# A change to a kernel

A Trainium2 kernel in raw Bass. Each change is traced through the code before it is run; then its result is given, and at the end why.

## The inputs

From the reference program:

~~~python
kernel_name = 'mk_metaformer_d1_conv_nchw128_r2_27ddea'
_drawn_inputs = setup_inputs
def setup_inputs(seed: int=0):
    np.random.seed(seed)
    _w = jnp.asarray
    def _rec_inputs():
        import jax
        import jax.numpy as jnp
        _gk = jax.random.key(seed)
        x = -7.109e-05 + 0.9999 * jax.random.normal(jax.random.fold_in(_gk, 1), (8, 64, 128, 128), jnp.float32)
        return x
    x = _rec_inputs()
    def _L0_conv_setup():
        import jax, jax.numpy as jnp
        import numpy as np
        C = 64
        GROUPS = 8
        EPS = 1e-05
        key = jax.random.key(seed)
        ks = jax.random.split(key, 7)
        x = jax.random.normal(ks[0], (8, C, 128, 128), dtype=jnp.float32)
        gn_w = jax.random.normal(ks[1], (C,), dtype=jnp.float32) * 0.02 + 1.0
        gn_b = jax.random.normal(ks[2], (C,), dtype=jnp.float32) * 0.02
        w1 = jax.random.normal(ks[3], (C, C), dtype=jnp.float32) * (1.0 / np.sqrt(C))
        b1 = jax.random.normal(ks[4], (C,), dtype=jnp.float32) * 0.02
        w2 = jax.random.normal(ks[5], (C, C), dtype=jnp.float32) * (1.0 / np.sqrt(C))
        b2 = jax.random.normal(ks[6], (C,), dtype=jnp.float32) * 0.02
        return {'x': x, 'gn_w': gn_w, 'gn_b': gn_b, 'w1': w1, 'b1': b1, 'w2': w2, 'b2': b2}
    _L0_conv_all = _L0_conv_setup()
    _L0_conv_in = {k: v for k, v in _L0_conv_all.items() if k in ('gn_w', 'gn_b', 'w1', 'b1', 'w2', 'b2')}
    del _L0_conv_all
    def _L0_ffn_setup():
        import jax, jax.numpy as jnp
        import numpy as np
        B, S, D, E, H, O, K = (256, 1024, 64, 32, 256, 64, 8)
        key = jax.random.key(seed)
        k0, k1, k2, k3 = jax.random.split(key, 4)
        x = jax.random.normal(k0, (B, S, D), dtype=jnp.float32)
        gate_w = jax.random.normal(k1, (E, D), dtype=jnp.float32) * (1.0 / np.sqrt(D))
        gate_b = jnp.zeros((E,), dtype=jnp.float32)
        weight1 = jax.random.uniform(k2, (E, D + 1, H), dtype=jnp.float32, minval=-1.0, maxval=1.0) * (1.0 / np.sqrt(D + 1))
        weight2 = jax.random.uniform(k3, (E, H + 1, O), dtype=jnp.float32, minval=-1.0, maxval=1.0) * (1.0 / np.sqrt(H + 1))
        return {'x': x, 'gate_w': gate_w, 'gate_b': gate_b, 'weight1': weight1, 'weight2': weight2}
    _L0_ffn_all = _L0_ffn_setup()
    _L0_ffn_in = {k: v for k, v in _L0_ffn_all.items() if k in ('gate_w', 'gate_b', 'weight1', 'weight2')}
    del _L0_ffn_all
    return {'x': x, 'L0_conv_gn_w': _L0_conv_in['gn_w'], 'L0_conv_gn_b': _L0_conv_in['gn_b'], 'L0_conv_w1': _L0_conv_in['w1'], 'L0_conv_b1': _L0_conv_in['b1'], 'L0_conv_w2': _L0_conv_in['w2'], 'L0_conv_b2': _L0_conv_in['b2'], 'L0_ffn_gate_w': _L0_ffn_in['gate_w'], 'L0_ffn_gate_b': _L0_ffn_in['gate_b'], 'L0_ffn_weight1': _L0_ffn_in['weight1'], 'L0_ffn_weight2': _L0_ffn_in['weight2']}
def setup_inputs(seed=0):
    import zlib
    import numpy as np
    out = dict(_drawn_inputs(seed))
    spreads = {'L0_ffn_gate_b': (0.0, 0.8)}
    factors = {'L0_conv_gn_w': 7.238,
     'L0_conv_gn_b': 8.0,
     'L0_conv_b1': 21.524,
     'L0_conv_b2': 5.331,
     'L0_ffn_gate_w': 8.0,
     'L0_ffn_weight1': 8.0,
     'L0_ffn_weight2': 8.0}
    for name, (base, spread) in spreads.items():
        noise = np.random.default_rng([zlib.crc32(name.encode()), seed]).standard_normal(out[name].shape)
        drawn = base * np.exp(spread * noise) if base else spread * noise
        out[name] = jnp.asarray(drawn.astype(out[name].dtype))
    for name, factor in factors.items():
        out[name] = (out[name] * factor).astype(out[name].dtype)
    return out
~~~

## The kernel

This version passes the check below. Parts that the changes do not touch are left out, as marked.

~~~python
from contextlib import ExitStack
import concourse.bass as bass
from concourse import mybir
F32 = mybir.dt.float32
F32R = mybir.dt.float32r
U32 = mybir.dt.uint32
ALU = mybir.AluOpType
ACT = mybir.ActivationFunctionType
AX = mybir.AxisListType
P = 128
C = 64
HALVES = 2
NB = 8
PIX = 128 * 128
HW = PIX // HALVES
CH = 512
SUB = 256
UN = 2 * CH
NU = HW // UN
NG = NU // 2
NE = 32
K = 8
HID = 256
EPS_C = 1e-6
EPS = 1e-5
GN_GROUP = 8
GATHERS = K * NE // P
ORDER = (0, 1, 5, 2, 3, 6, 4, 7)
SCATTERS = ((0, 0), (1, 0), (0, 1), (1, 1), (5, 0), (2, 0), (5, 1), (2, 1),
            (3, 0), (6, 0), (3, 1), (6, 1), (4, 0), (7, 0), (4, 1), (7, 1))
PIECES = 4
PIECE = HW // 2 // PIECES
RING = 6
CAND = PIECES * K
MRG = 2 * CAND + PIECES
SQC = 3
C_JOBS = {(0, 1): 0, (0, 2): 1, (0, 3): 2, (1, 1): 3, (2, 3): 4, (3, 0): 5, (3, 1): 6, (3, 2): 7}
S_JOBS = {(4, 2): 0, (4, 3): 1, (5, 1): 2, (5, 2): 3, (5, 3): 4, (6, 1): 5, (6, 2): 6, (6, 3): 7}
L_JOBS = {(1, 2): 0, (1, 3): 1, (2, 0): 2, (2, 2): 3}
M_JOB = (7, 2)
L_UNITS = (0, 1, 4, 5)
TOP_AT = {2: 0, 3: 1, 4: 2, 5: 3}
LATE_ADDS = (6, 7)
PAIR_AT, NORM_AT = (4, 5, 6), (4, 5, 6)
def jobs_of(it):
    p1, tl = it + 1 < NB, 1 <= it <= NB
    jobs = {}
    if p1:
        jobs.update({at: ("C", k) for at, k in C_JOBS.items()})
        jobs.update({at: ("S", k) for at, k in S_JOBS.items()})
    if tl:
        jobs.update({at: ("L", k) for at, k in L_JOBS.items()})
        jobs[M_JOB] = ("M", it - 1)
    return jobs
def job_count(it, kind, k):
    before = sum(len(jobs_of(i)) for i in range(-1, it))
    order = [jobs_of(it)[at] for at in sorted(jobs_of(it))]
    return before + order.index((kind, k)) + 1
def mean_count(n, k):
    return k // 2 + 1 if n == 0 else NG + 2 * (n - 1) + k // 4 + 1
def mk_metaformer_kernel(nc, x, gn_w, gn_b, w1T, b1, w2T, b2, gateT, gate_b, e_w1, e_w2, *outs):
    ctx = ExitStack()
    with ctx:
        def sb(name, shape, dt=F32):
            return ctx.enter_context(nc.sbuf_tensor(name, shape, dt))
        def banks(name, n=1):
            return ctx.enter_context(nc.psum_tensor(name, [P, n * CH], F32))
        def sem(name):
            return ctx.enter_context(nc.semaphore(name))
        xs = [sb(f"xs{i}", [P, HW]) for i in range(2)]
        us = [sb(f"us{i}", [P, HW]) for i in range(2)]
        lg = sb("lg", [P, RING * PIECE])
        hid = sb("hid", [P, UN])
        tok = [sb(f"tok{i}", [P, HALVES, 8, C]) for i in range(2)]
        sqc = sb("sqc", [P, SQC * UN])
        sqx = sb("sqx", [P, 2 * UN])
        junk = sb("junk", [P, UN], mybir.dt.bfloat16)
        ident = sb("ident", [P, P])
        stat_w = sb("stat_w", [P, 8, 32])
        spread = sb("spread", [P, 16 * 64], F32R)
        second = sb("second", [P, 1])
        gsel = sb("gsel", [P, P])
        w1bd = sb("w1bd", [P, P])
        w1n = [sb(f"w1n{i}", [P, P]) for i in range(2)]
        cen = w1n[1]
        w2bd = sb("w2bd", [P, P])
        gbd = sb("gbd", [P, C])
        gcen = sb("gcen", [P, C])
# ... lines 89 to 129 left out
        def batches(ap):
            return ap.rearrange("p (b g c) -> p b g c", b=NB, g=GATHERS)
# ... lines 132 to 134 left out
        ew1 = us[0][0:C + 1, :].rearrange("d (e n) -> d e n", e=NE)
        ew2 = xs[0][:, 0:NE * 2 * C].rearrange("p (e k o) -> p e k o", e=NE, k=2)
        eb2 = gbd[0:NE, :]
        eq = xs[0][:, HW // 2:HW].rearrange("p (b f i) -> p b f i", b=NB, f=GATHERS)
        late = lg[:, 2 * PIECE:4 * PIECE]
        pool_f = late[0:C + 1, 0:NE * NB + 3 * NB]
# ... lines 141 to 157 left out
        h_banks, t_banks, add_banks = (pd, lgp, pt, st2), (bc_of[0], pc, st1, bc_of[1]), (pt, st2)
        w_in, x_in = sem("w_in"), [sem(f"x_in{m}") for m in range(NG)]
        const_p, const_v, const_d, const_t = sem("const_p"), sem("const_v"), sem("const_d"), sem("const_t")
        sumx_done, mean_ready, mean_steps = sem("sumx_done"), sem("mean_ready"), sem("mean_steps")
# ... lines 162 to 166 left out
        gnln_done, gny_ready, gnbias_ready, w1n_ready = (sem(n) for n in ("gnln_done", "gny_ready", "gnbias_ready", "w1n_ready"))
        c_done, h_done, d_done, x1_done = (sem(n) for n in ("c_done", "h_done", "d_done", "x1_done"))
        e_done, lcopy_done, t_done, tok_done = (sem(n) for n in ("e_done", "lcopy_done", "t_done", "tok_done"))
        sqx_done, grp_done = sem("sqx_done"), sem("grp_done")
        stored = [sem(f"stored{i}") for i in range(2)]
        msq_done, var2_ready, ln2_done, y2_ready = (sem(n) for n in ("msq_done", "var2_ready", "ln2_done", "y2_ready"))
# ... lines 173 to 186 left out
        pool_steps, const_steps = sem("pool_steps"), sem("const_steps")
        x_h = x.rearrange("b c (h m n) -> b h c m n", h=HALVES, m=NG)
        out_ts = [o.rearrange("(h u p t) c -> u p h (t c)", h=HALVES, u=NU, p=P) for o in outs]
        RSTD_STEPS, GN_STEPS, LN2_STEPS, TOP_STEPS, MRG_STEPS = 4, 7, 5, 11, 11
        def unit(buf, u, ring=NU):
            j = u % ring
            return buf[:, UN * j:UN * (j + 1)]
        def half_chunk(buf, u, h, sl):
            return buf[C * h:C * h + C, UN * u + CH * sl:UN * u + CH * sl + CH]
        bc_l = bc[:].rearrange("p (sl i r) -> p i sl r", sl=2, i=2)
        def place(b, i):
            return PIECE * ((PIECES * b + i) % RING)
        def piece(b, i):
            return lg[:, place(b, i):place(b, i) + PIECE]
        def used(eng, it, kind, k):
            eng.wait_ge(bc_used, job_count(it, kind, k))
        def wait(eng, s, value):
            if value > 0:
                eng.wait_ge(s, value)
        class Steps:
            def __init__(self, eng, s, base):
                self.eng, self.sem, self.base, self.n = eng, s, base, 0
            def __call__(self, ins):
                self.n += 1
                ins.then_inc(self.sem, 1)
                self.eng.wait_ge(self.sem, self.base + self.n)
        def newton(link, v, y, a, eps):
            link(nc.vector.scalar_tensor_tensor(out=a, in0=v, scalar=eps, in1=y, op0=ALU.add, op1=ALU.mult))
            link(nc.vector.scalar_tensor_tensor(out=a, in0=a, scalar=-0.5, in1=y, op0=ALU.mult, op1=ALU.mult))
        block = ctx.enter_context(nc.Block())
        @block.sync
        def _(sp):
            def load(b, m, slot):
                for h in range(HALVES):
                    sp.dma_start(xs[slot][C * h:C * h + C, 2 * UN * m:2 * UN * (m + 1)], x_h[b, h, :, m, :]).then_inc(x_in[m], 16)
            for m in range(NG):
                load(0, m, 0)
            for vec, src in enumerate((gn_w, gn_b, b1, b2)):
# ... lines 225 to 237 left out
            def load_weights(part):
                e = slice(NE // 4 * part, NE // 4 * (part + 1))
                if part == 0:
                    sp.wait_ge(grp_done, 7 * NG)
                    sp.dma_start(eb2, e_w2[:, HID, :]).then_inc(ew_in, 16)
                sp.dma_start(ew1[:, e], e_w1[e].rearrange("e d n -> d e n")).then_inc(ew_in, 16)
                for k in range(2):
                    sp.dma_start(ew2[:, e, k, :], e_w2[e, k * P:(k + 1) * P, :].rearrange("e p o -> p e o")).then_inc(ew_in, 16)
            def store(b, u):
                sp.wait_ge(tok_done, NU * b + u + 1)
                sp.dma_start(out_ts[b][u], tok[u % 2][:].rearrange("p h t c -> p h (t c)")).then_inc(stored[u % 2], 16)
            def step(it, s):
                par, (b, u) = it % 2, (it, s - 1) if s else (it - 1, NU - 1)
                if it == NB - 1 and 2 <= s <= 5:
                    load_weights(s - 2)
                if b >= 0:
                    store(b, u)
                if s == 0 and b >= 0 and it + 1 < NB:
                    sp.wait_ge(grp_done, NG * it)
                    load(it + 1, NG - 1, 1 - par)
                if it + 2 < NB and s >= 3 and s % 2 == 1:
                    sp.wait_ge(grp_done, NG * it + (s - 3) // 2 + 1)
                    load(it + 2, (s - 3) // 2, par)
            for it in range(NB):
# ... lines 262 to 265 left out
        def _(pe):
            def sum_group(dst, src, m, ring, first):
                for sub in range(2):
                    for w in range(2):
                        for sl in range(2):
                            c, q, col = 2 * w + sl, 2 * m + sub, UN * ((2 * m + w) % ring) + CH * sl + SUB * sub
                            mm = pe.matmul(dst[32 * c:32 * c + 32], stat_w[:, q, :], src[:, col:col + SUB],
                                           start=first and m == 0 and sub == 0, stop=True, skip_group_check=True)
                return mm
            def conv1(b, par, u):
                if u == 0:
                    pe.wait_ge(w1n_ready, 2 * b + 1)
                wait(pe, x1_done, NU * b + u)
                for h, sl in ((0, 0), (1, 1), (0, 1), (1, 0)):
                    r = slice(C * h, C * h + C)
                    mm = pe.matmul(cv[C * sl:C * sl + C, CH * h:CH * h + CH], w1n[par][r, r], half_chunk(us[par], u, h, sl),
                                   start=True, stop=True)
                mm.then_inc(c_done, 1)
            def conv2(b, u):
                pe.wait_ge(h_done, NU * b + u + 1)
                for sl, h in ((0, 0), (1, 1), (0, 1), (1, 0)):
                    r = slice(C * sl, C * sl + C)
                    mm = pe.matmul(cv[C * h:C * h + C, CH * sl:CH * sl + CH], w2bd[r, r], hid[r, CH * h:CH * h + CH],
                                   start=True, stop=True)
                mm.then_inc(d_done, 1)
            def tokens(b, par, u):
                pe.wait_ge(x1_done, NU * b + u + 1)
                wait(pe, tok_done, NU * b + u)
                wait(pe, lcopy_done, NU * b + u)
                for k in range(8):
                    for h in range(HALVES):
                        r = slice(C * h, C * h + C)
                        mm = pe.transpose(tl[:, CH * h + C * k:CH * h + C * k + C], unit(xs[par], u)[r, k:UN:8], ident[r, r])
                mm.then_inc(t_done, 1)
            def logits(b, par, u):
                pe.wait_ge(tok_done, NU * b + u + 1)
                for sl in range(2):
                    for sub in range(2):
                        for h in range(2):
                            c, col = 2 * sub + h, UN * u + CH * sl + SUB * sub
                            mm = pe.matmul(lgp[NE * c:NE * c + NE, SUB * sl:SUB * sl + SUB], gcen[:, NE * h:NE * h + NE],
                                           xs[par][:, col:col + SUB], start=True, stop=True)
                mm.then_inc(e_done, 1)
            def x1_sums(b, par, m):
                if m == 0:
                    wait(pe, var2_ready, b)
                pe.wait_ge(x1_done, NU * b + 2 * m + 2)
                sum_group(st2[:, 0:SUB], xs[par], m, NU, True)
            def x1_square_sums(b, m):
                pe.wait_ge(sqx_done, NU * b + 2 * m + 2)
                sum_group(st2[:, SUB:2 * SUB], sqx, m, 2, False).then_inc(grp_done, 1)
            def x_sums(n, m):
                if m == 0:
                    wait(pe, rstd_ready, n)
                pe.wait_ge(x_in[m], 32 * (n + 1))
                mm = sum_group(st1[:, 0:SUB], xs[n % 2], m, NU, True)
                if m % 2 == 1:
                    mm.then_inc(sumx_done, 1)
            def first_x_sums(m):
                pe.wait_ge(x_in[m], 32)
                wait(pe, mean_ready, m)
                sum_group(st2[:, 0:SUB], xs[0], m, NU, True).then_inc(sumx_done, 1)
            def xc_square_sums(n, m):
                pe.wait_ge(sqc_done, NU * n + 2 * m + 2)
                sum_group(st1[:, SUB:2 * SUB], sqc, m, SQC, n == 0).then_inc(sumsq_done, 1)
            def spread_at(it, at):
                if at in jobs_of(it):
                    spread_stat(it, *jobs_of(it)[at])
            def spread_stat(it, kind, k):
# ... lines 335 to 347 left out
                if it < 0:
                    out = first_banks[k % 2]
                    wait(pe, bc_used, job_count(it, kind, k) - 2)
                else:
                    wait(pe, bc_used, job_count(it, kind, k) - 1)
                if kind == "M":
                    pe.wait_ge(cnd4_ready, k + 1)
# ... lines 355 to 359 left out
                for i in range(2):
                    for sl in range(2):
# ... lines 362 to 365 left out
                        else:
                            c, w = 2 * (k % 2) + sl, 2 * C * (2 * (k // 2) + i)
                            weights, stat = spread[32 * c:32 * c + 32, w:w + 2 * C], mean_s if kind == "C" else rstd_s
                        mm = pe.matmul(out[:, CH * sl + SUB * i:CH * sl + SUB * i + SUB], weights,
                                       stat[32 * c:32 * c + 32, :], start=True, stop=True)
                mm.then_inc(bc_filled, 1)
            def norm_sums(n):
                pe.wait_ge(gnred_ready, 2 * (n + 1))
                if n == 0:
                    pe.wait_ge(const_p, 2)
                    pe.wait_ge(w_in, 16 * 18)
                pe.matmul(gn_p, gsel[:], gs[:], start=True, stop=True).then_inc(gnps_done, 1)
            def norm_bias(n):
                pe.wait_ge(gnbias_ready, n + 1)
                pe.matmul(gnb_p, w1bd[:], gt[:, 7:8], start=True, stop=True).then_inc(gnps_done, 1)
            def step(it, s):
                par, n = it % 2, it + 1
                conv, p1 = it < NB, n < NB
                b, u = (it, s - 1) if s else (it - 1, NU - 1)
                if conv:
                    conv1(it, par, s)
                if b >= 0:
                    tokens(b, b % 2, u)
                spread_at(it, (s, 0))
                if s == NU - 1 and p1:
                    norm_sums(n)
                if s % 2 == 0 and b >= 0 and s != 2:
                    if s == 4 and p1:
                        xc_square_sums(n, 3)
                    x1_sums(b, b % 2, u // 2)
                if s == 2 and p1:
                    x_sums(n, 2)
                    x_sums(n, 3)
                if s % 2 == 1 and s >= 3:
                    x1_square_sums(it, (s - 3) // 2)
                if s == 1 and p1:
                    xc_square_sums(n, 0)
                if not p1 and s in PAIR_AT:
                    spread_pixels(PAIR_AT.index(s))
                spread_at(it, (s, 1))
                if conv:
                    conv2(it, s)
                if s == NU - 1 and p1:
                    norm_bias(n)
                if b >= 0:
                    logits(b, b % 2, u)
                spread_at(it, (s, 2))
                if s == 0 and b >= 0:
                    x1_square_sums(b, NG - 1)
                if s == 2:
                    x1_sums(it, par, 0)
                if s == 1 and p1:
                    xc_square_sums(n, 1)
                if s == 3 and p1:
                    xc_square_sums(n, 2)
                if s in (5, 7) and n + 1 < NB:
                    x_sums(n + 1, (s - 5) // 2)
                spread_at(it, (s, 3))
            def prologue():
                for m in range(NG):
                    first_x_sums(m)
                    if m >= 1:
# ... lines 428 to 431 left out
                pe.matmul(lgp[:, 0:C], cen[:], gbd[:], start=True, stop=True).then_inc(const_t, 1)
                xc_square_sums(0, NG - 1)
                for k in range(NU):
                    spread_stat(-1, "S", k)
# ... lines 436 to 439 left out
            def pool_rows(b0, b1):
                for b in range(b0, b1):
                    for g in range(GATHERS):
                        mm = pe.matmul(pc[0:C, NE * b:NE * b + NE], zs[:, b, g, :], esel[:],
                                       start=(g == 0), stop=(g == GATHERS - 1))
                mm.then_inc(pool_done, 1)
            def spread_pixels(p):
                pe.wait_ge(diag_ready, p + 1)
                pe.wait_ge(bc_used, job_count(7, "L", 3) if p < 3 else job_count(8, "M", 7))
                wait(pe, eq_ready, p - 1)
                pe.matmul(bc_of[p % 2], ones[:], diags[p], start=True, stop=True).then_inc(pxr_done, 1)
            pe.wait_ge(const_v, 1)
            prologue()
            pe.wait_ge(const_v, 3)
            for it in range(NB):
                for s in range(NU):
                    step(it, s)
            tokens(NB - 1, 1, NU - 1)
            x1_sums(NB - 1, 1, NG - 1)
            logits(NB - 1, 1, NU - 1)
            x1_square_sums(NB - 1, NG - 1)
            pe.wait_ge(eq_ready, 3)
            for k in range(4):
# ... lines 463 to 468 left out
            pe.wait_ge(z_ready, 1)
            pe.wait_ge(x1_done, NU * NB)
            pool_rows(0, 6)
            spread_stat(NB, "M", NB - 1)
# ... lines 473 to 499 left out
            def expert_rows(half):
                for i, b in enumerate(ORDER[4 * half:4 * half + 4]):
                    mm = pe.matmul((lgp, pd)[half][:, C * i:C * i + C], eot[:, P * b:P * b + P], id2[:], start=True, stop=True)
                mm.then_inc(ob_done, 1)
            def add_rows(i):
                b = ORDER[i]
                pe.wait_ge(z_done, i + 1)
                wait(pe, row_ready, i - 1)
                for g in range(GATHERS):
                    col = GATHERS * C * (i // 2) + C * g
                    for f in range(GATHERS):
                        mm = pe.matmul(add_banks[i % 2][:, col:col + C], eq[:, b, f, P * g:P * g + P], zc[:, b, f, :],
                                       start=(f == 0), stop=(f == GATHERS - 1))
                mm.then_inc(add_done, 1)
            pe.wait_ge(eq_ready, 4)
            expert_rows(0)
            for i in range(NB):
                if i == 2:
                    expert_rows(1)
                add_rows(i)
        @block.scalar
        def _(act):
            def rsqrt_start(v, ln, y, eps, ln_done, y_ready, count):
                nc.scalar.activation(ln, v, ACT.Ln, bias=eps).then_inc(ln_done, 1)
                act.wait_ge(ln_done, count)
                nc.scalar.activation(y, ln, ACT.Exp, scale=-0.5).then_inc(y_ready, 1)
            def token_rsqrt(part, b0, b1):
                act.wait_ge(rvar_ready, part + 1)
                n = slice(GATHERS * b0, GATHERS * b1)
                rsqrt_start(tr[:, 1, n], tr[:, 3, n], tr[:, 2, n], 0.0, rln_done, ry_ready, part + 1)
            def relu(b, par, u):
                act.wait_ge(c_done, NU * b + u + 1)
                wait(act, d_done, NU * b + u)
                if u == 0:
                    act.wait_ge(w1n_ready, 2 * (b + 1))
                nc.scalar.activation(hid[:], cv[:], ACT.Relu, bias=b1n[:, par:par + 1]).then_inc(h_done, 1)
            def token_copy(b, u):
                act.wait_ge(t_done, NU * b + u + 1)
                wait(act, stored[u % 2], 16 * ((NU * b + u) // 2))
                nc.scalar.activation(tok[u % 2][:].rearrange("p h t c -> p (h t c)"), tl[:], ACT.Copy).then_inc(tok_done, 1)
            def logits_copy(b, u):
                act.wait_ge(e_done, NU * b + u + 1)
                i = PIECES * b + u // 2
                if i >= RING:
                    act.wait_ge(expl_done, i - RING + 1)
                col = place(b, u // 2) + CH * (u % 2)
                nc.scalar.activation(lg[:, col:col + CH], lgp, ACT.Copy).then_inc(lcopy_done, 1)
            def square_x1(b, par, u):
                act.wait_ge(x1_done, NU * b + u + 1)
                wait(act, grp_done, NG * b + u // 2)
                nc.scalar.activation(unit(sqx, u, 2), unit(xs[par], u), ACT.Square).then_inc(sqx_done, 1)
            def square_at(it, at):
                if at in jobs_of(it):
                    square_stat(it, *jobs_of(it)[at])
            def square_stat(it, kind, k):
                n = it + 1
                if kind == "C":
                    used(act, it, kind, k)
                    wait(act, sumsq_done, NG * n + (k - 1) // 2 if k >= SQC else NG * n)
                    nc.scalar.activation(unit(sqc, k, SQC), unit(us[n % 2], k), ACT.Square).then_inc(sqc_done, 1)
                if kind == "S":
                    used(act, it, kind, k)
                    wait(act, usq_done, NU * n + k)
                    if k == 0:
                        wait(act, gnred_ready, 2 * n)
                        wait(act, idx_ready, it - 1)
                    nc.scalar.activation(junk[:], unit(us[n % 2], k), ACT.Square, accum_out=gsq[:, k:k + 1]).then_inc(usq_done, 1)
            def explog(t, i):
                act.wait_ge(top_ready, PIECES * t + i + 1)
                nc.scalar.activation(piece(t, i), piece(t, i), ACT.Exp, bias=nmax[:, i:i + 1],
                                     accum_out=cnd[:, 2 * CAND + i:2 * CAND + i + 1]).then_inc(expl_done, 1)
            def ln2_mean_square(t):
                act.wait_ge(grp_done, NG * (t + 1))
                nc.scalar.activation(ta[:], st2[:, 0:SUB], ACT.Square).then_inc(msq_done, 1)
            def ln2_rsqrt(t):
                act.wait_ge(var2_ready, t + 1)
                rsqrt_start(v2[:], ta[:], y2[:], 0.0, ln2_done, y2_ready, t + 1)
            def merge_exps(m):
                act.wait_ge(bias_ready, m + 1)
                nc.scalar.activation(tval[:], pick[:, 0:GATHERS], ACT.Exp, bias=gbm[:, 1:2]).then_inc(tval_done, 1)
                nc.scalar.activation(dexp[:], cval[:, 0:4 * CAND:K].rearrange("p (r i) -> p r i", r=4), ACT.Exp,
                                     bias=gbm[:, 1:2]).then_inc(tval_done, 1)
            def ln1_rsqrt(n):
                act.wait_ge(sumsq_done, NG * (n + 1))
                if n == 0:
                    act.wait_ge(const_v, 2)
                nc.scalar.activation(lnv[:], st1[:, SUB:2 * SUB], ACT.Ln, bias=gt[:, 10:11]).then_inc(lnv_done, 1)
                act.wait_ge(lnv_done, n + 1)
                nc.scalar.activation(y0[:], lnv[:], ACT.Exp, scale=-0.5).then_inc(y0_ready, 1)
            def norm_rsqrt(n):
                act.wait_ge(gnv_ready, n + 1)
                rsqrt_start(gt[:, 3:4], gt[:, 8:9], gt[:, 4:5], 0.0, gnln_done, gny_ready, n + 1)
            def step(it, s):
                par, n, t = it % 2, it + 1, it - 1
                conv, p1 = it < NB, n < NB
                b, u = (it, s - 1) if s else (it - 1, NU - 1)
                if conv:
                    relu(it, par, s)
                if s == 1 and t >= 0:
                    ln2_rsqrt(t)
                if s == NU - 1 and p1:
                    norm_rsqrt(n)
                if b >= 0:
                    token_copy(b, u)
                if s == 4 and p1:
                    ln1_rsqrt(n)
                if t >= 0 and s - 1 in TOP_AT:
                    explog(t, TOP_AT[s - 1])
                square_at(it, (s, 0))
                if s == 0 and b >= 0:
                    square_x1(b, b % 2, u)
                square_at(it, (s, 1))
                if s >= 1:
                    square_x1(b, b % 2, u)
                if b >= 0:
                    logits_copy(b, u)
                square_at(it, (s, 2))
                if s == 0 and b >= 0:
                    ln2_mean_square(b)
                square_at(it, (s, 3))
                if not p1 and s == NORM_AT[1]:
                    token_rsqrt(0, 0, 6)
                if s == 0 and it >= 2:
                    merge_exps(it - 2)
            nc.scalar.preload_act_table_set("natural_log_exp_and_others")
            for k in range(NU):
                square_stat(-1, "C", k)
            ln1_rsqrt(0)
            for k in range(NU):
                square_stat(-1, "S", k)
            norm_rsqrt(0)
            for it in range(NB):
                for s in range(NU):
                    step(it, s)
            token_copy(NB - 1, NU - 1)
            square_x1(NB - 1, 1, NU - 1)
            logits_copy(NB - 1, NU - 1)
            ln2_mean_square(NB - 1)
            ln2_rsqrt(NB - 1)
            merge_exps(NB - 2)
            for i in range(PIECES):
                explog(7, i)
            merge_exps(7)
            token_rsqrt(1, 6, NB)
            nc.scalar.preload_act_table_set("gelu_and_others")
            for i in range(4):
                act.wait_ge(l1_done, i + 1)
                nc.scalar.activation(hg[:, CH * i:CH * i + CH], h_banks[i][:], ACT.Gelu).then_inc(gelu_done, 1)
        @block.vector
        def _(dve):
            def use_at(it, at):
                if at in jobs_of(it):
                    use_spread(it, *jobs_of(it)[at])
            def use_spread(it, kind, k):
                n, t = it + 1, it - 1
                stat = first_banks[k % 2] if it < 0 else bc
                dve.wait_ge(bc_filled, job_count(it, kind, k))
                if kind == "M":
                    m4 = mrg_p.rearrange("p (r c) -> p r c", r=4)
                    nc.vector.tensor_copy(cval[:].rearrange("p (r k) -> p r k", r=4), m4[:, :, 0:CAND])
                    ins = nc.vector.tensor_copy(mrg[:], m4[:, :, CAND:])
                elif kind == "L":
                    u = L_UNITS[k]
                    dve.wait_ge(lcopy_done, NU * t + u + 3)
                    lt = lg[:, place(t, u // 2):place(t, u // 2) + 2 * PIECE]
                    lt = lt.rearrange("p (i w sl r) -> p w i sl r", i=2, w=2, sl=2)[:, u % 2]
                    ins = nc.vector.tensor_tensor(lt, lt, bc_l, ALU.mult)
                elif kind == "C":
                    ins = nc.vector.tensor_tensor(unit(us[n % 2], k), unit(xs[n % 2], k), stat[:], ALU.subtract)
                else:
                    ins = nc.vector.tensor_tensor_reduce(unit(us[n % 2], k), unit(us[n % 2], k), stat[:], 1.0, 0.0,
                                                         ALU.mult, ALU.add, gsum[:, k:k + 1])
                ins.then_inc(bc_used, 1)
            def x1(b, par, u):
                dve.wait_ge(d_done, NU * b + u + 1)
                dve.wait_ge(s_done, NU * b + u + 1)
                xu = unit(xs[par], u)
                nc.vector.scalar_tensor_tensor(out=xu, in0=cv[:], scalar=vecs[:, 3:4], in1=xu,
                                               op0=ALU.add, op1=ALU.add).then_inc(x1_done, 1)
            def mean(n, k):
                stat, count = st2 if n == 0 else st1, mean_count(n, k)
                link = Steps(dve, mean_steps, count - 1)
                dve.wait_ge(sumx_done, count)
                link(nc.vector.tensor_copy(hi[:], stat[:, 0:SUB]))
                if k > 0:
                    used(dve, n - 1, "C", k - 1)
                nc.vector.scalar_tensor_tensor(out=mean_s[:], in0=hi[:].bitcast(F32), scalar=second[:], in1=stat[:, 0:SUB],
                                               op0=ALU.mult, op1=ALU.add).then_inc(mean_ready, 1)
            def rstd(n):
                link = Steps(dve, rstd_steps, RSTD_STEPS * n)
                dve.wait_ge(y0_ready, n + 1)
                newton(link, st1[:, SUB:2 * SUB], y0[:], tb[:], EPS_C)
                link(nc.vector.scalar_tensor_tensor(out=tb[:], in0=tb[:], scalar=1.5, in1=y0[:], op0=ALU.add, op1=ALU.mult))
                link(nc.vector.tensor_copy(hi[:], tb[:]))
                nc.vector.scalar_tensor_tensor(out=rstd_s[:], in0=hi[:].bitcast(F32), scalar=second[:], in1=tb[:],
                                               op0=ALU.mult, op1=ALU.add).then_inc(rstd_ready, 1)
            def group_norm(n):
                nxt = n % 2
# ... lines 698 to 704 left out
                link(nc.vector.scalar_tensor_tensor(out=gt[:, 2:3], in0=gt[:, 0:1], scalar=gt[:, 0:1], in1=gt[:, 1:2],
                                                    op0=ALU.mult, op1=ALU.subtract))
                link(nc.vector.tensor_scalar(gt[:, 2:3], gt[:, 2:3], -1.0, EPS, ALU.mult, ALU.add))
                nc.vector.tensor_scalar(gt[:, 3:4], gt[:, 2:3], EPS, None, ALU.max).then_inc(gnv_ready, 1)
                dve.wait_ge(gny_ready, n + 1)
                newton(link, gt[:, 3:4], gt[:, 4:5], gt[:, 5:6], 0.0)
                link(nc.vector.scalar_tensor_tensor(out=gt[:, 5:6], in0=gt[:, 5:6], scalar=1.5, in1=gt[:, 4:5],
                                                    op0=ALU.add, op1=ALU.mult))
                link(nc.vector.tensor_tensor(gt[:, 6:7], vecs[:, 0:1], gt[:, 5:6], ALU.mult))
                nc.vector.scalar_tensor_tensor(out=gt[:, 7:8], in0=gt[:, 0:1], scalar=gt[:, 6:7], in1=vecs[:, 1:2],
                                               op0=ALU.mult, op1=ALU.subtract).then_inc(gnbias_ready, 1)
                nc.vector.tensor_scalar(w1n[nxt][:], w1bd[:], gt[:, 6:7], None, ALU.mult).then_inc(w1n_ready, 1)
                assert link.n == GN_STEPS, link.n
            def norm_bias(n):
                nxt = n % 2
                dve.wait_ge(gnps_done, 2 * n + 2)
                nc.vector.tensor_tensor(b1n[:, nxt:nxt + 1], vecs[:, 2:3], gnb_p, ALU.subtract).then_inc(w1n_ready, 1)
            ln2 = Steps(dve, ln2_steps, 0)
            def ln2_variance(t):
                link = ln2
                dve.wait_ge(msq_done, t + 1)
                link(nc.vector.scalar_tensor_tensor(out=st2[:, SUB:2 * SUB], in0=st2[:, SUB:2 * SUB], scalar=EPS, in1=ta[:],
                                                    op0=ALU.add, op1=ALU.subtract))
                nc.vector.tensor_scalar(v2[:], st2[:, SUB:2 * SUB], EPS, None, ALU.max).then_inc(var2_ready, 1)
            def ln2_rstd(t):
                link = ln2
                dve.wait_ge(y2_ready, t + 1)
                newton(link, v2[:], y2[:], tb[:], 0.0)
                link(nc.vector.scalar_tensor_tensor(out=tb[:], in0=tb[:], scalar=1.5, in1=y2[:], op0=ALU.add, op1=ALU.mult))
                link(nc.vector.tensor_copy(hi[:], tb[:]))
                nc.vector.scalar_tensor_tensor(out=rstd2_s[:], in0=hi[:].bitcast(F32), scalar=second[:], in1=tb[:],
                                               op0=ALU.mult, op1=ALU.add).then_inc(rstd2_ready, 1)
                assert link.n == LN2_STEPS * (t + 1), link.n
            def top_values(t, i):
                link = Steps(dve, top_steps, TOP_STEPS * t + 2 * i)
                for k in range(2 * (i // 2), 2 * (i // 2) + 2):
                    used(dve, t + 1, "L", k)
                link(nc.vector.max(cnd[:, K * i:K * i + K], piece(t, i)))
            def top_places(t, i):
                link = Steps(dve, top_steps, TOP_STEPS * t + 2 * i + 1)
                link(nc.vector.max_index(top_i[:, K * i:K * i + K], cnd[:, K * i:K * i + K], piece(t, i)))
                nc.vector.tensor_scalar(nmax[:, i:i + 1], cnd[:, K * i:K * i + 1], -1.0, None, ALU.mult).then_inc(top_ready, 1)
            def candidates(t):
                link = Steps(dve, top_steps, TOP_STEPS * t + 2 * PIECES)
                pix = cnd[:, CAND:2 * CAND]
                link(nc.vector.tensor_scalar(top_hi[:], top_i[:], 0xFFFFFF00, None, ALU.bitwise_and))
                link(nc.vector.scalar_tensor_tensor(out=pix, in0=top_i[:], scalar=rowoff[:], in1=top_hi[:],
                                                    op0=ALU.add, op1=ALU.add))
                link(nc.vector.tensor_tensor(pix, pix, pixbase[:], ALU.add))
                assert link.n + 2 * PIECES == TOP_STEPS, link.n
                dve.wait_ge(expl_done, PIECES * (t + 1))
                nc.vector.tensor_tensor(cnd4[:], cnd[:].unsqueeze(1).broadcast_to([P, 4, MRG]),
                                        kmask[:].unsqueeze(2).broadcast_to([P, 4, MRG]), ALU.mult).then_inc(cnd4_ready, 1)
            def merge_pixels(it, m):
                link = Steps(dve, mrg_steps, MRG_STEPS * m)
# ... lines 760 to 765 left out
                link(nc.vector.tensor_tensor(mine[:], best[:].rearrange("p (a k) -> p a k", k=4),
                                             kmask[:].unsqueeze(1).broadcast_to([P, 2 * GATHERS, 4]), ALU.mult))
                link(nc.vector.tensor_reduce(pick[:], mine[:], AX.X, ALU.add))
                nc.vector.tensor_tensor(gbm[:, 1:2], gate_bias[:], gbm[:, 0:1], ALU.subtract).then_inc(bias_ready, 1)
                for f in range(GATHERS):
                    ins = nc.vector.scalar_tensor_tensor(out=onehot[:, f], in0=iota[:], scalar=pick[:, GATHERS + f:GATHERS + f + 1],
                                                         in1=cpix, op0=ALU.is_equal, op1=ALU.mult)
                link(ins)
                link(nc.vector.tensor_reduce(pxf[:], onehot.rearrange("p f r k -> p f (r k)"), AX.X, ALU.add))
# ... lines 775 to 777 left out
            def merge_values(m, link):
                dve.wait_ge(tval_done, 2 * (m + 1))
                link(nc.vector.tensor_tensor(djunk[:], dexp[:], mrg[:, :, CAND:], ALU.mult))
                link(nc.vector.tensor_reduce(gbm[:, 2:3], djunk[:].rearrange("p r k -> p (r k)"), AX.X, ALU.add))
                link(nc.vector.reciprocal(gbm[:, 3:4], gbm[:, 2:3]))
                nc.vector.tensor_scalar(tv_all[:, m, :], tval[:], gbm[:, 3:4], None, ALU.mult).then_inc(idx_ready, 1)
                assert link.n == MRG_STEPS, link.n
            merging = {}
            def step(it, s):
                par, n, t = it % 2, it + 1, it - 1
                p1 = n < NB
                if s == 0 and p1 and n > 0:
                    mean(n, 0)
                if s == NU - 1 and p1:
                    group_norm(n)
                use_at(it, (s, 0))
                if t >= 0 and s in TOP_AT:
                    top_values(t, TOP_AT[s])
                use_at(it, (s, 1))
                if s == 1 and t >= 0:
                    ln2_rstd(t)
                x1(it, par, s)
                if s == 2 and p1:
                    mean(n, 4)
                if s == 4 and p1:
                    rstd(n)
                if s == NU - 1 and p1:
                    norm_bias(n)
                if not p1 and s in PAIR_AT:
                    equal_pixels(PAIR_AT.index(s))
                use_at(it, (s, 2))
                if t >= 0 and s in TOP_AT:
                    top_places(t, TOP_AT[s])
                use_at(it, (s, 3))
                if s == 0 and t >= 0:
                    ln2_variance(t)
                if s == 0 and it >= 2:
                    merge_values(it - 2, merging.pop(it - 2))
                if s == 6 and t >= 0:
                    candidates(t)
                if s == NU - 1 and t >= 0:
                    merging[t] = merge_pixels(it, t)
                if not p1:
                    if s == 2:
                        nc.vector.memset(ones[:], 1.0)
                    if s in NORM_AT:
                        token_norm(0, 0, 6, (NORM_AT.index(s),))
                    if s + 1 in PAIR_AT:
                        diagonals(PAIR_AT.index(s + 1))
            lns = Steps(dve, ln_steps, 0)
            def token_norm(part, b0, b1, stages=(0, 1, 2)):
# ... lines 829 to 834 left out
                if 0 in stages:
                    dve.wait_ge(rows_in[part], 16 * GATHERS * (b1 - b0))
                    lns(nc.vector.tensor_reduce(mean, r, AX.X, ALU.add))
                    lns(nc.vector.tensor_scalar(mean, mean, 1.0 / C, None, ALU.mult))
                    lns(nc.vector.tensor_tensor(zz, r, mean.unsqueeze(2).broadcast_to(shape), ALU.subtract))
                if 1 in stages:
                    lns(nc.vector.tensor_tensor(q, zz, zz, ALU.mult))
                    lns(nc.vector.tensor_reduce(var, q, AX.X, ALU.add))
                    nc.vector.tensor_scalar(var, var, 1.0 / C, EPS, ALU.mult, ALU.add).then_inc(rvar_ready, 1)
                if 2 in stages:
                    dve.wait_ge(ry_ready, part + 1)
                    newton(lns, var, y, a, 0.0)
                    lns(nc.vector.scalar_tensor_tensor(out=rs, in0=a, scalar=1.5, in1=y, op0=ALU.add, op1=ALU.mult))
                    lns(nc.vector.tensor_tensor(ws, rs, tv_all[:, b0:b1].rearrange("p b g -> p (b g)"), ALU.mult))
                    nc.vector.tensor_tensor(zz, zz, ws.unsqueeze(2).broadcast_to(shape), ALU.mult).then_inc(z_ready, 1)
            def diagonals(p):
                dve.wait_ge(idx_ready, 2 * p + 2)
                pairs = px_all[:, 2 * p:2 * p + 2, :].rearrange("p b g -> p (b g)")
                shape = [P, 2 * GATHERS, P]
                nc.vector.tensor_tensor(diags[p].rearrange("p (n i) -> p n i", i=P), ident[:].unsqueeze(1).broadcast_to(shape),
                                        pairs.unsqueeze(2).broadcast_to(shape), ALU.mult).then_inc(diag_ready, 1)
            def equal_pixels(p):
                dve.wait_ge(pxr_done, p + 1)
                for i, b in enumerate((2 * p, 2 * p + 1)):
                    for f in range(GATHERS):
                        ins = nc.vector.tensor_scalar(eq[:, b, f, :], bc_of[p % 2][:, SUB * i:SUB * i + SUB],
                                                      px_all[:, b, f:f + 1], None, ALU.is_equal)
                ins.then_inc(eq_ready, 1)
                dve.wait_ge(eq_ready, p + 1)
# ... lines 864 to 882 left out
            nc.vector.tensor_copy(spread[:].rearrange("p (r y) -> p r y", y=C), tb[:, 0:16].unsqueeze(2).broadcast_to([P, 16, C]))
            nc.vector.tensor_scalar(second[:], tb[:, 16:17], -1.0, None, ALU.mult)
            nc.vector.tensor_reduce(kmask[:], ident[:].rearrange("p (k e) -> p k e", k=4), AX.X, ALU.add)
            cs(nc.vector.tensor_reduce(esel[:], ident[:].rearrange("p (k e) -> p e k", k=4), AX.X, ALU.add))
# ... lines 887 to 906 left out
            for it in range(NB):
                for s in range(NU):
                    step(it, s)
            ln2_variance(NB - 1)
            ln2_rstd(NB - 1)
# ... lines 912 to 941 left out
                    pd[rows, 0:NE // 2 * NB].rearrange("o (e b) -> o e b", b=NB).unsqueeze(1).broadcast_to(shape), ALU.add)
            ins.then_inc(eo_ready, 1)
            def contributions(half):
                dve.wait_ge(ob_done, half + 1)
                shape = [P, GATHERS, C]
                for i, b in enumerate(ORDER[4 * half:4 * half + 4]):
                    nc.vector.tensor_tensor(zc[:, b], (lgp, pd)[half][:, C * i:C * i + C].unsqueeze(1).broadcast_to(shape),
                                            tv_all[:, b].unsqueeze(2).broadcast_to(shape), ALU.mult).then_inc(z_done, 1)
            def result_rows(i):
                dve.wait_ge(add_done, i + 1)
                rv = rows_all[:, ORDER[i]].rearrange("p g c -> p (g c)")
                col = GATHERS * C * (i // 2)
                nc.vector.tensor_tensor(rv, rv, add_banks[i % 2][:, col:col + GATHERS * C], ALU.add).then_inc(row_ready, 1)
            contributions(0)
            for i in range(NB):
                result_rows(i)
                if i == 1:
                    contributions(1)
        @block.gpsimd
        def _(pool):
            cp = Steps(pool, pool_steps, 0)
            cp(nc.gpsimd.memset(ident[:], 0.0))
            nc.gpsimd.affine_select(out=ident[:], in_=ident[:], compare_op=ALU.not_equal, fill=1.0, base=0,
                                    pattern=[[-1, P]], channel_multiplier=1).then_inc(const_p, 1)
            nc.gpsimd.iota(iota[:], pattern=[[CAND, 4], [1, CAND]], base=0, channel_multiplier=0, allow_small_or_imprecise_dtypes=True)
            cp(nc.gpsimd.memset(gsel[:], 1.0 / (GN_GROUP * PIX)))
            for h in range(HALVES):
                v = gsel[C * h:C * h + C, :].rearrange("p (a g i) -> p a g i", a=2, g=C // GN_GROUP)
                pat = [[0, 2], [-GN_GROUP, C // GN_GROUP], [0, GN_GROUP]]
                cp(nc.gpsimd.affine_select(out=v, in_=v, compare_op=ALU.is_ge, fill=0.0, base=0, pattern=pat,
                                           channel_multiplier=1))
                pat = [[0, 2], [GN_GROUP, C // GN_GROUP], [0, GN_GROUP]]
                ins = nc.gpsimd.affine_select(out=v, in_=v, compare_op=ALU.is_ge, fill=0.0, base=GN_GROUP - 1, pattern=pat,
                                              channel_multiplier=-1)
            ins.then_inc(const_p, 1)
            def gather(b):
                for q in range(2):
                    pool.wait_ge(stored[q], 16 * (NU // 2) * (b + 1))
                pool.wait_ge(idx_ready, b + 1)
                for g in range(GATHERS):
                    nc.gpsimd.indirect_dma_start(
                        rows_all[:, b, g, :], None, outs[b],
                        bass.IndirectOffsetOnAxis(ap=idx_all[:, b, g:g + 1], axis=0)).then_inc(rows_in[b >= 6], 16)
            def add(n, k):
                used(pool, n - 1, "S", k)
                if k in LATE_ADDS:
                    pool.wait_ge(x1_done, NU * n + 2)
                xu, su = unit(xs[n % 2], k), unit(us[n % 2], k)
                nc.gpsimd.tensor_tensor(xu, xu, su, ALU.add).then_inc(s_done, 1)
            pool.wait_ge(const_p, 2)
            for n in range(NB):
                for k in range(NU):
                    add(n, k)
            for b in range(6):
                gather(b)
            pool.wait_ge(expl_done, PIECES * (NB - 1))
            pool.wait_ge(h_done, NU * NB)
            pool.wait_ge(d_done, NU * NB)
            nc.gpsimd.memset(pool_f, 1.0)
            nc.gpsimd.memset(eot, 0.0).then_inc(zero_ready, 1)
            gather(6)
            gather(7)
            before = [0] * len(outs)
            for b, g in SCATTERS:
                pool.wait_ge(row_ready, ORDER.index(b) + 1)
                wait(pool, scattered[b], 16 * before[b])
                nc.gpsimd.indirect_dma_start(
                    outs[b], bass.IndirectOffsetOnAxis(ap=idx_all[:, b, g:g + 1], axis=0),
                    rows_all[:, b, g, :], None).then_inc(scattered[b], 16)
                before[b] += 1
            for q in range(len(outs)):
                pool.wait_ge(scattered[q], 16 * before[q])
def kernel(x, L0_conv_gn_w, L0_conv_gn_b, L0_conv_w1, L0_conv_b1, L0_conv_w2, L0_conv_b2,
           L0_ffn_gate_w, L0_ffn_gate_b, L0_ffn_weight1, L0_ffn_weight2):
    import numpy as np
    import concourse.bacc as bacc
    from concourse.bass_utils import run_bass_kernel_spmd
    ins = {
        "x": np.ascontiguousarray(x).reshape(NB, C, PIX),
        "gn_w": L0_conv_gn_w, "gn_b": L0_conv_gn_b,
        "w1T": np.asarray(L0_conv_w1).T, "b1": L0_conv_b1,
        "w2T": np.asarray(L0_conv_w2).T, "b2": L0_conv_b2,
        "gateT": np.asarray(L0_ffn_gate_w).T, "gate_b": L0_ffn_gate_b,
        "e_w1": L0_ffn_weight1, "e_w2": L0_ffn_weight2,
    }
    nc = bacc.Bacc("TRN2", target_bir_lowering=False, num_devices=1)
    arrays, args = {}, []
    for name, a in ins.items():
        a = np.ascontiguousarray(a)
        arrays[f"in_{name}"] = a
        args.append(nc.dram_tensor(f"in_{name}", a.shape, mybir.dt.from_np(a.dtype), kind="ExternalInput").ap())
    names = [f"out_rows{b}" for b in range(NB)]
    for name in names:
        args.append(nc.dram_tensor(name, (PIX, C), F32, kind="ExternalOutput").ap())
    mk_metaformer_kernel(nc, *args)
    r = run_bass_kernel_spmd(nc, [arrays], core_ids=[0])
    got = np.stack([r.results[0][name] for name in names])
    return np.ascontiguousarray(got.transpose(0, 2, 1)).reshape(NB, C, 128, 128)
~~~

## The check

Each version is built for the chip and then run in the instruction-level simulator with its race detector on. The run must end, and the outputs must be finite and agree with the reference within bounds. A version can fail by a data race, a semaphore race, a deadlock, NaN or inf, wrong values, a read of memory that it has not written, or a refusal by the build. The simulator fills memory that was never written with NaN and refuses most reads of bytes that still belong to an earlier tile.

## Change 1, to the kernel above

~~~diff
--- before.py
+++ after.py
@@ -40,7 +40,7 @@
 M_JOB = (7, 2)
 L_UNITS = (0, 1, 4, 5)
 TOP_AT = {2: 0, 3: 1, 4: 2, 5: 3}
-LATE_ADDS = (6, 7)
+ADDS_AT = {4: (0,), 5: (1, 2), 6: (3, 4), 7: (5, 6), 0: (7,)}
 PAIR_AT, NORM_AT = (4, 5, 6), (4, 5, 6)
 def jobs_of(it):
     p1, tl = it + 1 < NB, 1 <= it <= NB
@@ -544,10 +544,6 @@
                     act.wait_ge(expl_done, i - RING + 1)
                 col = place(b, u // 2) + CH * (u % 2)
                 nc.scalar.activation(lg[:, col:col + CH], lgp, ACT.Copy).then_inc(lcopy_done, 1)
-            def square_x1(b, par, u):
-                act.wait_ge(x1_done, NU * b + u + 1)
-                wait(act, grp_done, NG * b + u // 2)
-                nc.scalar.activation(unit(sqx, u, 2), unit(xs[par], u), ACT.Square).then_inc(sqx_done, 1)
             def square_at(it, at):
                 if at in jobs_of(it):
                     square_stat(it, *jobs_of(it)[at])
@@ -606,11 +602,7 @@
                 if t >= 0 and s - 1 in TOP_AT:
                     explog(t, TOP_AT[s - 1])
                 square_at(it, (s, 0))
-                if s == 0 and b >= 0:
-                    square_x1(b, b % 2, u)
                 square_at(it, (s, 1))
-                if s >= 1:
-                    square_x1(b, b % 2, u)
                 if b >= 0:
                     logits_copy(b, u)
                 square_at(it, (s, 2))
@@ -632,7 +624,6 @@
                 for s in range(NU):
                     step(it, s)
             token_copy(NB - 1, NU - 1)
-            square_x1(NB - 1, 1, NU - 1)
             logits_copy(NB - 1, NU - 1)
             ln2_mean_square(NB - 1)
             ln2_rsqrt(NB - 1)
@@ -984,14 +975,28 @@
                         bass.IndirectOffsetOnAxis(ap=idx_all[:, b, g:g + 1], axis=0)).then_inc(rows_in[b >= 6], 16)
             def add(n, k):
                 used(pool, n - 1, "S", k)
-                if k in LATE_ADDS:
-                    pool.wait_ge(x1_done, NU * n + 2)
                 xu, su = unit(xs[n % 2], k), unit(us[n % 2], k)
                 nc.gpsimd.tensor_tensor(xu, xu, su, ALU.add).then_inc(s_done, 1)
             pool.wait_ge(const_p, 2)
-            for n in range(NB):
-                for k in range(NU):
-                    add(n, k)
+            for k in range(NU):
+                add(0, k)
+            def square_x1(b, u):
+                pool.wait_ge(x1_done, NU * b + u + 1)
+                wait(pool, grp_done, NG * b + u // 2)
+                xu = unit(xs[b % 2], u)
+                nc.gpsimd.tensor_tensor(unit(sqx, u, 2), xu, xu, ALU.mult).then_inc(sqx_done, 1)
+            def step(it, s):
+                b, u = (it, s - 1) if s else (it - 1, NU - 1)
+                n = it + 1 if s else it
+                if b >= 0:
+                    square_x1(b, u)
+                if 0 < n < NB:
+                    for k in ADDS_AT.get(s, ()):
+                        add(n, k)
+            for it in range(NB):
+                for s in range(NU):
+                    step(it, s)
+            step(NB, 0)
             for b in range(6):
                 gather(b)
             pool.wait_ge(expl_done, PIECES * (NB - 1))
~~~

### Trace

1. The hunks, in diff order.
- `LATE_ADDS` goes and `ADDS_AT = {4: (0,), 5: (1, 2), 6: (3, 4), 7: (5, 6), 0: (7,)}` comes. It indexes the units of `xs` and `us` handled by Pool adds.
- The scalar block loses `square_x1`, which read `xs`, wrote `sqx`, incremented `sqx_done`, and waited on `x1_done` and `grp_done`.
- The scalar `step` loses its two calls, at s == 0 and s >= 1. The scalar tail loses the call for unit 7 of image 7.
- Pool's `add` loses `pool.wait_ge(x1_done, NU * n + 2)` for k in 6 and 7.
- The Pool loop over all n and k becomes `add(0, k)` for eight units, then a Pool `square_x1` by `tensor_tensor` mult, a Pool `step(it, s)` for it 0..7, and `step(NB, 0)`. The `gather(b)` loop for b < 6 now follows all of that.

2. Operand check of the new instruction. `nc.gpsimd.tensor_tensor(unit(sqx, u, 2), xu, xu, ALU.mult)` has SBUF operands only, [128, 1024] fp32, two inputs at partition 0 and an SBUF output. PSUM is untouched, so the PSUM rule in the Trainium skill's PSUM page is kept. The shape matches, and the value is the same square that ACT computed.

3. Is the ring in `sqx` still protected? Square (b, u) waits for `grp_done` at 4b + u//2.
- b = 0, u = 0 and 1: value 0, no wait.
- u = 2: waits for 1, the group that read units 0 and 1.
- b = 7, u = 7: waits for 31, group m = 2 of image 7.
- PE reads `sqx` behind `pe.wait_ge(sqx_done, NU * b + 2 * m + 2)`.

All increments of `sqx_done` come from Pool, one per square, in order of u. The guard is the same as it was on ACT, and `wait(pool, grp_done, NG * b + u // 2)` closes it.

4. Can `xs` be overwritten while Pool squares it? `load(it + 2, m, par)` waits for `grp_done` at 4·it + m + 1. That increment follows the PE read of `sqx`, which follows `sqx_done` of units 2m and 2m+1. The read of `xs` is therefore finished. `load_weights(0)` waits for `grp_done` at 28, which covers every square of image 6.

5. Does Pool read what a different Pool core wrote? The Trainium skill's GPSIMD page warns of stale bytes across cores. Both instructions are elementwise over the same partitions, and between `add(n, k)` and the square of that unit lies the DVE write, awaited by `x1_done`. No cross-core read arises.

6. Which ACT accesses leaned on the two removed waits?
- `relu` has its own `c_done` and `d_done` waits.
- `token_copy` has `t_done` and `stored`.
- `logits_copy` has `e_done` and `expl_done`.
- `ln2_mean_square` has `grp_done` at 4(t+1), and `square_stat` has `used` and its own counts.

Each remaining instruction keeps its own waits, so likely no ACT access is left bare.

7. Does the new Pool order block a middle image? For n = 3 the adds run in it = 2.
- Pool step 4: square u = 3 (`x1_done` 20), then add 0, which needs S job 0 of it = 2, done by DVE at (4, 2).
- Pool step 5: square u = 4 (`x1_done` 21), then adds 1 and 2, jobs at (4, 3) and (5, 1).
- Pool step 6: square u = 5, then adds 3 and 4, jobs at (5, 2) and (5, 3).
- Pool step 7: square u = 6, then adds 5 and 6, jobs at (6, 1) and (6, 2).
- Pool (3, 0): square u = 7 of image 2, then add 7.

DVE's `x1(3, 0)` needs `s_done` at 25, supplied by add 0. `x1(3, 7)` needs 32, supplied by add 7. PE's `x1_square_sums(2, 1)` at s = 5 needs `sqx_done` at 20, supplied at Pool step 4, ahead of adds 1 and 2. PE's group 2 at s = 7 needs 22, supplied at Pool step 6. The steady state runs without a cycle.

8. What of the removed late wait? `add(n, 6)` still has `used(pool, n - 1, "S", k)`, which follows both the C read of `xs` and the S write of `us`. In the new code add 6 sits at Pool step 7 and add 7 at step 0. The DVE rewrite of either unit waits for `s_done`. No hazard shows here.

9. The last trip: what else did Pool issue during it = 7? In the old code Pool ended its adds after `add(7, 7)`, whose late wait was `x1_done` at 7·8 + 2 = 58. That value arrives at step 1 of it = 7. The gathers of images 0 to 5 followed at once.

In the new code the queue before `gather(0)` holds Pool steps (7, 0) to (7, 7) and (8, 0). These contain the squares of image 7:
- (7, 1): u = 0, `x1_done` 57.
- (7, 5): u = 4, `x1_done` 61.
- (7, 7): u = 6, `x1_done` 63.
- (8, 0): u = 7, `x1_done` 64.

So no gather is issued before `x1_done` reaches 64.

10. Who consumes those gathers, and when? DVE's `step(7, s)` has `if not p1:` (n = 8), and inside it `if s in NORM_AT: token_norm(0, 0, 6, (NORM_AT.index(s),))`. `NORM_AT` is (4, 5, 6), so s = 4 selects stage 0. The printed line is `dve.wait_ge(rows_in[part], 16 * GATHERS * (b1 - b0))`, with part 0: 16·2·6 = 192.

`gather` increments `rows_in[b >= 6]`, index 0 for b < 6, by 16 per g: 6·2·16 = 192. All twelve gathers are required, and Pool is the only printed issuer.

11. Does the wait close into a cycle? At it = 7, s = 4, DVE has done `x1(7, 4)`, so `x1_done` is 56 + 5 = 61. It then reaches `token_norm` stage 0 and waits for `rows_in[0]` at 192, which is still 0.

Pool goes through square u = 4 at (7, 5), which needs 61 and `grp_done` at 30. PE supplies that group at step 5 if it arrives there. The next Pool square, u = 5, needs `x1_done` at 62. That increment belongs to `x1(7, 5)`, which DVE issues only in step 5, behind the blocked wait.

Pool waits for DVE, and DVE waits for the gathers behind Pool's own wait. PE and ACT cannot help: `x1_done` has only DVE's `x1` as printed source. The cycle needs no particular timing.

12. Left-out lines: part of `token_norm` (829 to 834) is not shown, but the wait and the count are printed. The aliases in 141 to 157 are hidden and are not needed for this finding.

13. Weighing. Ring, loads, ACT order and steady-state adds all close. The moved gathers do not: DVE at (7, 4) waits for `rows_in[0]` 192, while Pool waits for `x1_done` 62 in front of `gather(0)`. No data race or wrong value was found ahead of it, and the block is certain on every schedule. The forecast is a hang in the last image's trip.

Verdict before the run: it deadlocks (chance of passing: 2 in 100).

### Result

The version deadlocked.

~~~text
DeadlockException: Deadlock detected!
simulate(): machine quiescent with 8 timeline(s) still parked — deadlock:
  Core 0: DVE waits for PL, PL waits for DVE.
  Core 0: DVE is stuck at I-7745 (TensorReduce, kernel.py:828): rows_in0 (Sem156) is 0 and must be >= 192. PL I-8347 (DMACopy, kernel.py:973) would add 16, but comes 8 instructions after I-8334, where PL is stuck; 11 more instructions would add to it.
  Core 0: PL is stuck at I-8334 (EventSemaphore, just before kernel.py:987): x1_done (Sem133) is 61 and must be >= 62. DVE I-7759 (TensorScalarPtr, kernel.py:668) would add 1, but comes 8 instructions after I-7745, where DVE is stuck; 2 more instructions would add to it.
  Core 0: PE is stuck at I-4698 (EventSemaphore, just before kernel.py:450): diag_ready (Sem182) is 1 and must be >= 2. DVE I-7752 (TensorTensor, kernel.py:845) would add 1, but comes 4 instructions after I-7745, where DVE is stuck; 2 more instructions would add to it.
  Core 0: SP is stuck at I-300 (DMACopy, kernel.py:248): tok_done (Sem137) is 61 and must be >= 62. ACT I-6221 (Activation, kernel.py:539) would add 1, but comes 7 instructions after I-6210, where ACT is stuck; 2 more instructions would add to it.
  Core 0: ACT is stuck at I-6210 (EventSemaphore, just before kernel.py:546): e_done (Sem134) is 60 and must be >= 61. PE I-4713 (Matmult, kernel.py:306) would add 1, but comes 13 instructions after I-4698, where PE is stuck; 3 more instructions would add to it.
~~~

## Trying a fix

Steps 9 to 11 found this. DVE parks on `rows_in0` at 0 of 192; Pool parks on `x1_done` at 61 of 62, in front of the gathers. The twelve gathers must be queued before square u = 5 of image 7; after Pool step (7, 2) they keep their old ordering after `x1_done` 58.

~~~diff
--- before.py
+++ after.py
@@ -997,7 +997,8 @@
                 for s in range(NU):
                     step(it, s)
+                    if it == NB - 1 and s == 2:
+                        for b in range(6):
+                            gather(b)
             step(NB, 0)
-            for b in range(6):
-                gather(b)
             pool.wait_ge(expl_done, PIECES * (NB - 1))
             pool.wait_ge(h_done, NU * NB)
~~~

Pool reaches the gathers with square (7, 1) done. `gather(5)` needs `idx_ready` at 6, supplied by DVE at (7, 0), and `stored` at 384, covered by image 5. No supplier of either waits for a later square, so `rows_in[0]` can reach 192. Squares 2 to 7 then follow their `x1_done` and `grp_done` counts. The remaining risk is a race at the end over hidden aliases of `sqx` or `xs`, which the hang could have hidden. Chance of passing: 88 in 100.

The patched version passed the check.

The run confirms that the wait at 192 is met and that no race appeared over the hidden aliases the forecast feared; the patched version was not run on a chip. The patch cures the fault. All squares and adds stay on Pool; squares u = 2 to 7 of image 7 now queue behind the six gathers' waits. After Pool step (7, 3), where square u = 2 needs `x1_done` 59 and `grp_done` 29, they would also stay clear of this cycle: the failed run shows Pool past both waits while DVE was parked. The cycle closes only where the gathers stand behind square u = 5, which needs `x1_done` 62.

## Why change 1 failed

The rule comes from the code and the message: waits in two in-order instruction streams must not form a cycle. Before the change Pool had no squares to issue, so its last `x1_done` wait ahead of the gathers was the late one in `add`, met before DVE asked for the rows. A chip would hang too (not run), since the cycle of waits needs no particular timing.

The trace in hindsight. The forecast was right, by the real cause. Steps 9 to 11 decided it, and they hold. The result confirms step 11's conditional that PE supplies `grp_done` 30 at step 5: Pool got past it, and PE is parked later, at `diag_ready`. Step 12 names the hidden part of `token_norm`; the printed wait sufficed. Steps 3 to 8, on the `sqx` ring, the loads and the dropped late wait, agree with the pass of the patched version, which keeps those lines. That pass settles nothing about the chip.

To carry over. When work with its own semaphore waits moves onto an in-order queue ahead of instructions already there, find every consumer of those later instructions. Check that no wait now in front of them needs a step which that consumer issues after its own wait, especially in the last trip.
